# Deeper gather and scatter rings on the pool queue, and residual sums kept in PSUM for the dense and edge paths

A Trainium2 kernel in raw Bass, reviewed for correctness before it was run.

## The reference

~~~python
import numpy as np
import jax
import jax.numpy as jnp
def _softmax(x, axis=-1):
    return jax.nn.softmax(x, axis=axis)
def _gelu(x):
    return jax.nn.gelu(x, approximate=True)
def _silu(x):
    return jax.nn.silu(x)
def _sigmoid(x):
    return jax.nn.sigmoid(x)
def _layernorm(x, axis=-1, eps=1e-05):
    m = jnp.mean(x, axis=axis, keepdims=True)
    v = jnp.var(x, axis=axis, keepdims=True)
    return (x - m) / jnp.sqrt(v + eps)
def _scatter_add(tgt, idx, src, axis=0):
    return tgt.at[idx].add(src)
def _segment_sum(src, seg, n):
    return jax.ops.segment_sum(src, seg, n)
kernel_name = 'mk_gnn_resnorm_d1_gnn_r64_16dd03'
def setup_inputs(seed: int=0):
    np.random.seed(seed)
    _w = jnp.asarray
    def _rec_inputs():
        import jax
        import jax.numpy as jnp
        _gk = jax.random.key(seed)
        x = -0.0001006 + 1 * jax.random.normal(jax.random.fold_in(_gk, 1), (100000, 96), jnp.float32)
        src = jax.random.randint(jax.random.fold_in(_gk, 2), (25000,), 0, 100000, jnp.int32)
        dst = jax.random.randint(jax.random.fold_in(_gk, 3), (25000,), 0, 100000, jnp.int32)
        _o = jnp.argsort(dst, stable=True)
        src = src[_o]
        dst = dst[_o]
        edge_attr_32 = 0.000196303 + 1.00016 * jax.random.normal(jax.random.fold_in(_gk, 11), (25000, 32), jnp.float32)
        return (x, src, dst, edge_attr_32)
    x, src, dst, edge_attr_32 = _rec_inputs()
    def _L0_gnn_setup():
        import jax, jax.numpy as jnp
        import numpy as np
        N, E = (50000, 12500)
        DIN = DOUT = 96
        DE = 32
        def _egnn_conv(x, src, dst, edge_attr, W_msg, W_edge, W_root, b):
            msg = x[src] @ W_msg + edge_attr @ W_edge
            agg = jax.ops.segment_max(msg, dst, num_segments=x.shape[0])
            agg = jnp.where(jnp.isneginf(agg), 0.0, agg)
            return agg + x @ W_root + b
        key = jax.random.key(seed)
        ks = jax.random.split(key, 10)
        rn = lambda k, sh, sc: jax.random.normal(k, sh, jnp.float32) * sc
        return {'X': rn(ks[0], (N, DIN), 1.0), 'edge_index': jax.random.randint(ks[1], (2, E), 0, N, jnp.int32), 'edge_attr': rn(ks[2], (E, DE), 1.0), 'W1_msg': rn(ks[3], (DIN, DOUT), DIN ** (-0.5)), 'W1_edge': rn(ks[4], (DE, DOUT), DE ** (-0.5)), 'W1_root': rn(ks[5], (DIN, DOUT), DIN ** (-0.5)), 'b1': jnp.zeros((DOUT,), jnp.float32), 'W2_msg': rn(ks[6], (DOUT, DOUT), DOUT ** (-0.5)), 'W2_edge': rn(ks[7], (DE, DOUT), DE ** (-0.5)), 'W2_root': rn(ks[8], (DOUT, DOUT), DOUT ** (-0.5)), 'b2': jnp.zeros((DOUT,), jnp.float32)}
    _L0_gnn_all = _L0_gnn_setup()
    _L0_gnn_in = {k: v for k, v in _L0_gnn_all.items() if k in ('W1_msg', 'W1_edge', 'W1_root', 'b1', 'W2_msg', 'W2_edge', 'W2_root', 'b2')}
    del _L0_gnn_all
    return {'x': x, 'src': src, 'dst': dst, 'edge_attr_32': edge_attr_32, 'L0_gnn_W1_msg': _L0_gnn_in['W1_msg'], 'L0_gnn_W1_edge': _L0_gnn_in['W1_edge'], 'L0_gnn_W1_root': _L0_gnn_in['W1_root'], 'L0_gnn_b1': _L0_gnn_in['b1'], 'L0_gnn_W2_msg': _L0_gnn_in['W2_msg'], 'L0_gnn_W2_edge': _L0_gnn_in['W2_edge'], 'L0_gnn_W2_root': _L0_gnn_in['W2_root'], 'L0_gnn_b2': _L0_gnn_in['b2']}
def reference(x, src, dst, edge_attr_32, L0_gnn_W1_msg, L0_gnn_W1_edge, L0_gnn_W1_root, L0_gnn_b1, L0_gnn_W2_msg, L0_gnn_W2_edge, L0_gnn_W2_root, L0_gnn_b2):
    import jax
    import jax.numpy as jnp
    def _L0_gnn_ref(X, edge_index, edge_attr, W1_msg, W1_edge, W1_root, b1, W2_msg, W2_edge, W2_root, b2):
        import jax, jax.numpy as jnp
        import numpy as np
        N, E = (50000, 12500)
        DIN = DOUT = 96
        DE = 32
        def _egnn_conv(x, src, dst, edge_attr, W_msg, W_edge, W_root, b):
            msg = x[src] @ W_msg + edge_attr @ W_edge
            agg = jax.ops.segment_max(msg, dst, num_segments=x.shape[0])
            agg = jnp.where(jnp.isneginf(agg), 0.0, agg)
            return agg + x @ W_root + b
        src, dst = (edge_index[0], edge_index[1])
        c1 = jax.nn.leaky_relu(_egnn_conv(X, src, dst, edge_attr, W1_msg, W1_edge, W1_root, b1))
        c2 = jax.nn.leaky_relu(_egnn_conv(c1, src, dst, edge_attr, W2_msg, W2_edge, W2_root, b2))
        return c2
    edge_index = jnp.stack([src, dst])
    x = _layernorm(x + _L0_gnn_ref(x, edge_index, edge_attr_32, L0_gnn_W1_msg, L0_gnn_W1_edge, L0_gnn_W1_root, L0_gnn_b1, L0_gnn_W2_msg, L0_gnn_W2_edge, L0_gnn_W2_root, L0_gnn_b2), axis=-1)
    return x
_drawn_inputs = setup_inputs
def setup_inputs(seed=0):
    import zlib
    import numpy as np
    out = dict(_drawn_inputs(seed))
    spreads = {'L0_gnn_b1': (0.0, 0.1), 'L0_gnn_b2': (0.0, 0.1)}
    factors = {}
    for name, (base, spread) in spreads.items():
        noise = np.random.default_rng([zlib.crc32(name.encode()), seed]).standard_normal(out[name].shape)
        drawn = base * np.exp(spread * noise) if base else spread * noise
        out[name] = jnp.asarray(drawn.astype(out[name].dtype))
    for name, factor in factors.items():
        out[name] = (out[name] * factor).astype(out[name].dtype)
    return out
~~~

## The kernel before

This version passed the check below.

~~~python
import concourse.bass as bass
from concourse import mybir
from contextlib import ExitStack
P = 128
N, D = 100000, 96
E, DE = 25000, 32
TPC = 4
CH = TPC * P
NCH = -(-E // CH)
EP = NCH * CH
NT = NCH * TPC
J = 8
HJ = J // 2
PN = P * J
NQ = -(-N // PN)
TAIL = (N - (NQ - 1) * PN) // J
R = 4
RD = 8
XR = 4
YR = 4
FAR = 1 << 20
FMAX = 3.4028234663852886e38
EPS = 1e-5
SLOPE = 0.01
ZCOL = 1500
NZ = N * D // (P * ZCOL)
NA = 6
NS = 35
NM = 33
VROWS = 2
AHEAD = 4
OPEN = 2
LAND = 4
CLEARS = 40
assert N * D % (P * ZCOL) == 0 and NZ == NCH + 1 and NQ == 2 * NCH and (N - (NQ - 1) * PN) % J == 0
def spread(count, ticks, first):
    return {t: range(first + t * count // ticks, first + (t + 1) * count // ticks) for t in range(ticks)}
STEPS_A = spread(NA, NCH, 0)
STEPS_S = spread(NS, NCH, NA)
STEPS_B = spread(NM, NCH, NA + NS)
LATE = NA + NS + NM
STEPS_B[NCH] = range(LATE, LATE + 1)
STEPS_B[NCH + 1] = range(LATE + 1, LATE + 2)
STEPS_Z = spread(NZ, CLEARS, 0)
EARLY = {t: t // 6 for t in range(5, 6 * RD, 6)}
def gnn_kernel(nc, x, xt, src, dst, dst_next, dst_row, dst_prev, aside, eat,
               w1m, w1e, w1r, b1, w2m, w2e, w2r, b2, out):
    f32 = mybir.dt.float32
    i32 = mybir.dt.int32
    ALU = mybir.AluOpType
    ACT = mybir.ActivationFunctionType
    table = nc.dram_tensor("agg1_table", (N + EP, D), f32, kind="Internal").ap()
    mask_row = nc.dram_tensor("mask_row", (P, NT), f32, kind="Internal").ap()
    root_keep = nc.dram_tensor("root_keep", (NCH, D, CH), f32, kind="Internal").ap()
    table_z = table[0:N, :].rearrange("n d -> (n d)").rearrange("(k p c) -> k p c", p=P, c=ZCOL)
    mask_c = mask_row.rearrange("p t -> (p t)").rearrange("(c o e) -> c o e", o=1, e=CH)
    x_q = x[0:(NQ - 1) * PN, :].rearrange("(q p j) d -> q p (j d)", p=P, j=J)
    x_tail = x[(NQ - 1) * PN:N, :].rearrange("(p j) d -> p (j d)", j=J)
    out_q = out[0:(NQ - 1) * PN, :].rearrange("(q p j) d -> q p (j d)", p=P, j=J)
    out_tail = out[(NQ - 1) * PN:N, :].rearrange("(p j) d -> p (j d)", j=J)
    ctx = ExitStack()
    with ctx:
        def sb(name, shape, dt=f32):
            return ctx.enter_context(nc.sbuf_tensor(name, shape, dt))
        def pb(name, shape):
            return ctx.enter_context(nc.psum_tensor(name, shape, f32))
        def sem(name):
            return ctx.enter_context(nc.semaphore(name))
        def sems(name, n):
            return [sem(f"{name}{i}") for i in range(n)]
        ident = sb("ident", [P, P])
        wm1 = sb("wm1", [P, D])
        wm2 = sb("wm2", [P, D])
        wr1 = sb("wr1", [D + 1, D])
        wr2 = sb("wr2", [D + 1, D])
        b1c = sb("b1c", [D, 1])
        b1s = sb("b1s", [D, 1])
        epsc = sb("epsc", [P, 1])
        zero = sb("zero", [P, ZCOL])
        src_i = sb("src_i", [P, NT], i32)
        own_i = sb("own_i", [P, NT], i32)
        dst_i = sb("dst_i", [P, NT], i32)
        dst_n = sb("dst_n", [P, NT], i32)
        end_i = sb("end_i", [P, NT], i32)
        pair_i = sb("pair_i", [P, NT], i32)
        aside_i = sb("aside_i", [P, NT], i32)
        aside_d = sb("aside_d", [P, NT])
        eq_c = sb("eq_c", [P, NT])
        row_d = sb("row_d", [P, NT], i32)
        row_p = sb("row_p", [P, NT], i32)
        row_m = sb("row_m", [P, NT])
        g_src = sb("g_src", [P, R, TPC * D])
        g_dst = sb("g_dst", [P, RD, TPC * D])
        xe = sb("xe", [P, R, CH])
        mask = sb("mask", [D, R, CH])
        mx1 = sb("mx1", [D, 2, CH])
        mx2 = sb("mx2", [D, 2, CH])
        rt1 = sb("rt1", [D, R, CH])
        xd = sb("xd", [D, 2, CH])
        c1d = sb("c1d", [D + 1, 2, CH])
        nat = sb("nat", [P, NT, D])
        xtb = sb("xtb", [D + 1, XR, PN])
        xn = sb("xn", [P, XR, J * D])
        c1t = sb("c1t", [D + 1, 2, PN])
        yo = sb("yo", [P, YR, J * D])
        stat = sb("stat", [P, 2, J, 3])
        std = sb("std", [P, 2, J])
        rstd = sb("rstd", [P, 2, J])
        shift = sb("shift", [P, 2, J])
        estat = sb("estat", [P, 2, TPC, 3])
        estd = sb("estd", [P, 2, TPC])
        erstd = sb("erstd", [P, 2, TPC])
        eshift = sb("eshift", [P, 2, TPC])
        ps_1 = pb("ps_1", [P, 2, CH])
        ps_z = pb("ps_z", [P, 2, CH])
        ps_t = pb("ps_t", [P, CH])
        ps_m = pb("ps_m", [P, CH])
        ps_r = pb("ps_r", [P, CH])
        ps_n = pb("ps_n", [P, CH])
        s_const = sem("s_const")
        s_src = sem("s_src")
        s_index = sem("s_index")
        s_ident0 = sem("s_ident0")
        s_ident = sem("s_ident")
        s_epsc = sem("s_epsc")
        s_zero = sem("s_zero")
        s_ones = sem("s_ones")
        s_prep = sem("s_prep")
        s_b1s = sem("s_b1s")
        s_mask_w = sem("s_mask_w")
        s_cleared = sem("s_cleared")
        l_src = sems("l_src", R)
        l_dst = sems("l_dst", RD)
        l_ea = sems("l_ea", R)
        l_mask = sems("l_mask", R)
        l_rt = sems("l_rt", R)
        k_rt = sems("k_rt", R)
        l_xt = sems("l_xt", XR)
        l_xn = sems("l_xn", XR)
        o_st = sems("o_st", YR)
        s_stored = sem("s_stored")
        s_under = sem("s_under")
        sc_t = sems("sc_t", LAND)
        sc_o = sems("sc_o", LAND)
        a_t = sem("a_t")
        a_xe = sem("a_xe")
        a_m = sem("a_m")
        a_scan = sem("a_scan")
        a_r = sem("a_r")
        a_rc = sem("a_rc")
        a_n = sem("a_n")
        a_nc = sem("a_nc")
        b_t = sem("b_t")
        b_z1 = sem("b_z1")
        b_c1 = sem("b_c1")
        b_m = sem("b_m")
        b_scan = sem("b_scan")
        b_own = sem("b_own")
        b_xd = sem("b_xd")
        b_r = sem("b_r")
        b_t1 = sem("b_t1")
        b_c1d = sem("b_c1d")
        b_n = sem("b_n")
        b_nc = sem("b_nc")
        e_u = sem("e_u")
        e_y = sem("e_y")
        e_stats = sem("e_stats")
        e_std = sem("e_std")
        e_rstd = sem("e_rstd")
        e_shift = sem("e_shift")
        e_done = sem("e_done")
        d_1 = sem("d_1")
        d_t1 = sem("d_t1")
        d_c1 = sem("d_c1")
        d_2 = sem("d_2")
        d_r = sem("d_r")
        d_u = sem("d_u")
        d_y = sem("d_y")
        d_stats = sem("d_stats")
        d_std = sem("d_std")
        d_rstd = sem("d_rstd")
        d_shift = sem("d_shift")
        d_done_v = sem("d_done_v")
        d_done_a = sem("d_done_a")
        block = ctx.enter_context(nc.Block())
        def cols(j):
            return slice(j * P, (j + 1) * P)
        def row(j):
            return slice(j * D, (j + 1) * D)
        def half(h):
            return slice(h * CH, (h + 1) * CH)
        def halfrow(h):
            return slice(h * HJ * D, (h + 1) * HJ * D)
        def real(q):
            return 0 <= q < NQ
        def on_vector(q):
            return VROWS if q < NA + NS or q >= LATE else 0
        @block.gpsimd
        def _(pool):
            nc.gpsimd.memset(ident[:, :], 0.0).then_inc(s_ident0, 1)
            pool.wait_ge(s_ident0, 1)
            nc.gpsimd.affine_select(out=ident[:, :], in_=ident[:, :], compare_op=ALU.not_equal,
                                    fill=1.0, base=0, pattern=[[-1, P]],
                                    channel_multiplier=1).then_inc(s_ident, 1)
            def gather(rows, index, c, where, k, landed):
                for r in range(TPC):
                    t = c * TPC + r
                    nc.gpsimd.indirect_dma_start(
                        out=where[:, k, row(r)], out_offset=None, in_=rows,
                        in_offset=bass.IndirectOffsetOnAxis(ap=index[:, t:t + 1], axis=0),
                    ).then_inc(landed[k], 16)
            def scatter(rows, c, landed, rows_done):
                for r in range(TPC):
                    t = c * TPC + r
                    pool.wait_ge(rows_done, c + 1)
                    if t >= OPEN:
                        pool.wait_ge(landed[(t - OPEN) % LAND], 16 * ((t - OPEN) // LAND + 1))
                    nc.gpsimd.indirect_dma_start(
                        out=rows, out_offset=bass.IndirectOffsetOnAxis(ap=end_i[:, t:t + 1], axis=0),
                        in_=nat[:, t, :], in_offset=None).then_inc(landed[t % LAND], 16)
            pool.wait_ge(s_src, 16)
            for c in range(NCH):
                if c >= R:
                    pool.wait_ge(a_t, c - R + 1)
                gather(x, src_i, c, g_src, c % R, l_src)
                if c in EARLY:
                    pool.wait_ge(s_prep, 10)
                    gather(x, own_i, EARLY[c], g_dst, EARLY[c], l_dst)
            pool.wait_ge(s_cleared, 16 * NZ)
            for c in range(NCH):
                scatter(table, c, sc_t, a_nc)
            for k in range(LAND):
                pool.wait_ge(sc_t[k], 16 * ((NT + LAND - 1 - k) // LAND))
            for c in range(NCH):
                e = NCH + c
                if c >= R:
                    pool.wait_ge(b_t, c - R + 1)
                else:
                    pool.wait_ge(a_t, e - R + 1)
                gather(table[0:N, :], src_i, c, g_src, e % R, l_src)
                o = c + AHEAD
                if RD <= o < NCH:
                    pool.wait_ge(e_y, o - RD + 1)
                    gather(x, own_i, o, g_dst, o % RD, l_dst)
            for c in range(NCH):
                last = (c + 1) * TPC - 1
                pool.wait_ge(s_stored, nc.gpsimd.value_load(pair_i[P - 1:P, last:last + 1], min_val=1, max_val=NQ))
                pool.sem_inc(s_under, 1)
                pool.wait_ge(s_under, c + 1)
                scatter(out, c, sc_o, e_done)
            for k in range(LAND):
                pool.wait_ge(sc_o[k], 16 * ((NT + LAND - 1 - k) // LAND))
        @block.sync
        def _(sp):
            sp.dma_start(src_i[:, :], src).then_inc(s_src, 16)
            sp.dma_start(dst_i[:, :], dst).then_inc(s_index, 16)
            sp.dma_start(dst_n[:, :], dst_next).then_inc(s_index, 16)
            sp.dma_start(row_d[:, :], dst_row).then_inc(s_index, 16)
            sp.dma_start(row_p[:, :], dst_prev).then_inc(s_index, 16)
            sp.dma_start(aside_i[:, :], aside).then_inc(s_index, 16)
            for to, of in ((wm1[0:D, :], w1m), (wm1[D:P, :], w1e), (wr1[0:D, :], w1r), (b1c[:, :], b1),
                           (wm2[0:D, :], w2m), (wm2[D:P, :], w2e), (wr2[0:D, :], w2r),
                           (wr1[D:D + 1, :], b1.rearrange("d o -> o d")),
                           (wr2[D:D + 1, :], b2.rearrange("d o -> o d"))):
                sp.dma_start(to, of).then_inc(s_const, 16)
            def load_pair(q):
                if not real(q):
                    return
                k = q % XR
                if q >= XR:
                    sp.wait_ge(d_1, 2 * (q - XR) + 2)
                sp.dma_start(xtb[0:D, k, :], xt[q]).then_inc(l_xt[k], 16)
                if q >= XR:
                    sp.wait_ge(d_y, q - XR + 1)
                if q < NQ - 1:
                    sp.dma_start(xn[:, k, :], x_q[q]).then_inc(l_xn[k], 16)
                else:
                    sp.dma_start(xn[0:TAIL, k, :], x_tail).then_inc(l_xn[k], 16)
            def store_pair(q):
                if not real(q):
                    return
                k = q % YR
                sp.wait_ge(d_done_v, q + 1)
                sp.wait_ge(d_done_a, q + 1)
                if q < NQ - 1:
                    sp.dma_start(out_q[q], yo[:, k, :]).then_inc(o_st[k], 16)
                else:
                    sp.dma_start(out_tail, yo[0:TAIL, k, :]).then_inc(o_st[k], 16)
                if q >= 1:
                    stored(q - 1)
            def stored(q):
                sp.wait_ge(o_st[q % YR], 16 * (q // YR) + 16)
                sp.sem_inc(s_stored, 1)
            def dense(steps):
                for d in steps:
                    load_pair(d + 2)
                    store_pair(d - 3)
            def load_edges(c, e, product_done, scan_done):
                k = e % R
                if c >= R:
                    sp.wait_ge(product_done, c - R + 1)
                    sp.wait_ge(scan_done, c - R + 1)
                sp.dma_start(xe[D:P, k, :], eat[c]).then_inc(l_ea[k], 16)
                sp.dma_start(mask[:, k, :], mask_c[c].to_broadcast([D, CH])).then_inc(l_mask[k], 16)
            def keep_root(c):
                k = c % R
                sp.wait_ge(a_rc, c + 1)
                sp.dma_start(root_keep[c], rt1[:, k, :]).then_inc(k_rt[k], 16)
            load_pair(0)
            load_pair(1)
            sp.wait_ge(s_prep, 10)
            sp.dma_start(mask_row, row_m[:, :]).then_inc(s_mask_w, 16)
            sp.wait_ge(s_mask_w, 16)
            load_edges(0, 0, a_r, a_scan)
            load_edges(1, 1, a_r, a_scan)
            for t in range(NCH):
                if t + 2 < NCH:
                    load_edges(t + 2, t + 2, a_r, a_scan)
                if t >= 1:
                    keep_root(t - 1)
                dense(STEPS_A[t])
            keep_root(NCH - 1)
            for t in range(NCH):
                dense(STEPS_S[t])
            def load_back(c):
                if c >= NCH:
                    return
                k = c % R
                if c >= R:
                    sp.wait_ge(b_c1, c - R + 1)
                sp.dma_start(rt1[:, k, :], root_keep[c]).then_inc(l_rt[k], 16)
                load_edges(c, NCH + c, b_m, b_scan)
            for k in range(R):
                sp.wait_ge(k_rt[k], 16 * ((NCH + R - 1 - k) // R))
            sp.wait_ge(a_r, NCH)
            sp.wait_ge(a_scan, NCH)
            load_back(0)
            load_back(1)
            for t in range(NCH):
                load_back(t + 2)
                dense(STEPS_B[t])
            dense(range(LATE, NQ + 3))
            stored(NQ - 1)
            for k in range(YR):
                sp.wait_ge(o_st[k], 16 * ((NQ + YR - 1 - k) // YR))
        @block.tensor
        def _(pe):
            pe.wait_ge(s_ident, 1)
            pe.wait_ge(s_const, 9 * 16)
            pe.wait_ge(s_ones, 3)
            def forward(rows, done):
                for r in range(TPC):
                    last = nc.tensor.transpose(ps_t[0:D, cols(r)], rows[:, row(r)], ident[:, :])
                last.then_inc(done, 1)
            def product(ps, w, t, done):
                nc.tensor.matmul(ps[0:D, :], w, t, start=True, stop=True).then_inc(done, 1)
            def layer1(q, h):
                if not real(q):
                    return
                k = q % XR
                if h == 0:
                    pe.wait_ge(l_xt[k], 16 * (q // XR) + 16)
                if q >= 1:
                    pe.wait_ge(d_c1, 2 * (q - 1) + h + 1)
                nc.tensor.matmul(ps_1[0:D, h, :], wr1[:, :], xtb[:, k, half(h)],
                                 start=True, stop=True).then_inc(d_1, 1)
            def layer2(q, h):
                if not real(q):
                    return
                pe.wait_ge(d_c1, 2 * q + h + 1)
                if q >= 1:
                    pe.wait_ge(d_u, 2 * (q - 1) + h + 1)
                for j in range(HJ):
                    last = nc.tensor.matmul(ps_z[:, h, row(j)], c1t[:, q % 2, cols(h * HJ + j)], wr2[:, :],
                                            start=True, stop=True)
                last.then_inc(d_2, 1)
            def dense(steps, h):
                for d in steps:
                    layer2(d - 1, h)
                    layer1(d, h)
            def maxima_back(c):
                pe.wait_ge(a_scan, c + 1)
                if c >= 1:
                    pe.wait_ge(a_nc, c)
                for r in range(TPC):
                    last = nc.tensor.transpose(ps_n[:, row(r)], mx1[:, c % 2, cols(r)], ident[0:D, 0:D])
                last.then_inc(a_n, 1)
            for t in range(NCH):
                k = t % R
                pe.wait_ge(l_src[k], 64 * (t // R) + 64)
                if t >= 1:
                    pe.wait_ge(a_xe, t)
                forward(g_src[:, k, :], a_t)
                dense(STEPS_A[t], 0)
                if t >= 1:
                    maxima_back(t - 1)
                pe.wait_ge(l_ea[k], 16 * (t // R) + 16)
                if t >= 1:
                    pe.wait_ge(a_scan, t)
                pe.wait_ge(a_xe, t + 1)
                product(ps_m, wm1[:, :], xe[:, k, :], a_m)
                if t >= 1:
                    pe.wait_ge(a_rc, t)
                product(ps_r, wr1[0:D, :], xe[0:D, k, :], a_r)
                dense(STEPS_A[t], 1)
            maxima_back(NCH - 1)
            for t in range(NCH):
                for h in range(2):
                    dense(STEPS_S[t], h)
            def sums_back(c):
                pe.wait_ge(b_c1d, c + 1)
                pe.wait_ge(b_scan, c + 1)
                if c >= 1:
                    pe.wait_ge(e_u, c)
                else:
                    pe.wait_ge(a_nc, NCH)
                for r in range(TPC):
                    nc.tensor.matmul(ps_n[:, row(r)], c1d[:, c % 2, cols(r)], wr2[:, :], start=True, stop=False)
                    last = nc.tensor.matmul(ps_n[:, row(r)], mx2[:, c % 2, cols(r)], ident[0:D, 0:D],
                                            start=False, stop=True)
                last.then_inc(b_n, 1)
            for c in range(NCH + 1):
                e = NCH + c
                k = e % R
                if c < NCH:
                    pe.wait_ge(l_src[k], 64 * (e // R) + 64)
                    if c >= 1:
                        pe.wait_ge(b_xd, c)
                    else:
                        pe.wait_ge(a_xe, NCH)
                    forward(g_src[:, k, :], b_t)
                    dense(STEPS_B[c], 0)
                else:
                    dense(STEPS_B[c], 0)
                    dense(STEPS_B[c], 1)
                if c >= 1:
                    sums_back(c - 1)
                if c < NCH:
                    pe.wait_ge(l_dst[c % RD], 64 * (c // RD) + 64)
                    pe.wait_ge(b_z1, c + 1)
                    forward(g_dst[:, c % RD, :], b_own)
                    dense(STEPS_B[c], 1)
                    pe.wait_ge(b_c1, c + 1)
                    pe.wait_ge(l_ea[k], 16 * (e // R) + 16)
                    if c >= 1:
                        pe.wait_ge(b_scan, c)
                    else:
                        pe.wait_ge(a_scan, NCH)
                    product(ps_m, wm2[:, :], xe[:, k, :], b_m)
                    pe.wait_ge(b_xd, c + 1)
                    if c >= 1:
                        pe.wait_ge(b_c1d, c)
                    else:
                        pe.wait_ge(a_rc, NCH)
                    nc.tensor.matmul(ps_r[0:D, :], wr1[0:D, :], xd[:, c % 2, :], start=True, stop=False)
                    for r in range(TPC):
                        last = nc.tensor.matmul(ps_r[0:D, cols(r)], nat[:, c * TPC + r, :], ident[:, :],
                                                start=False, stop=r == TPC - 1)
                    last.then_inc(b_r, 1)
            for d in range(LATE + 1, NQ + 1):
                for h in range(2):
                    dense(range(d, d + 1), h)
        @block.scalar
        def _(act):
            act.wait_ge(s_epsc, 1)
            act.wait_ge(s_zero, 1)
            act.wait_ge(s_const, 9 * 16)
            act.wait_ge(s_b1s, 1)
            def clear(i):
                act.dma_start(table_z[i], zero[:, :]).then_inc(s_cleared, 16)
            def copy(to, of, done):
                nc.scalar.activation(to, of, ACT.Copy).then_inc(done, 1)
            def dense_t1(q, h):
                if not real(q):
                    return
                act.wait_ge(d_1, 2 * q + h + 1)
                if q >= 2:
                    act.wait_ge(d_2, 2 * (q - 2) + h + 1)
                nc.scalar.activation(c1t[0:D, q % 2, half(h)], ps_1[0:D, h, :],
                                     ACT.Copy, scale=SLOPE).then_inc(d_t1, 1)
            def dense_r(q, h):
                if not real(q):
                    return
                act.wait_ge(d_2, 2 * q + h + 1)
                if q >= YR and h == 0:
                    act.wait_ge(o_st[q % YR], 16 * (q // YR))
                nc.scalar.activation(yo[:, q % YR, halfrow(h)], ps_z[:, h, 0:HJ * D],
                                     ACT.Relu, scale=1.0 - SLOPE).then_inc(d_r, 1)
            def dense_std(q):
                if not real(q):
                    return
                act.wait_ge(d_stats, q + 1)
                if q >= 2:
                    act.wait_ge(d_rstd, q - 1)
                nc.scalar.activation(std[:, q % 2, :], stat[:, q % 2, :, 2], ACT.Sqrt,
                                     bias=epsc[:, :], scale=1.0 / D).then_inc(d_std, 1)
            def dense_norm(q):
                if not real(q):
                    return
                act.wait_ge(d_shift, q + 1)
                for j in range(on_vector(q), J):
                    last = nc.scalar.activation(yo[:, q % YR, row(j)], yo[:, q % YR, row(j)], ACT.Identity,
                                                bias=shift[:, q % 2, j:j + 1], scale=rstd[:, q % 2, j:j + 1])
                last.then_inc(d_done_a, 1)
            def dense_head(steps):
                for d in steps:
                    dense_std(d - 2)
                    dense_r(d - 1, 0)
                    dense_t1(d, 0)
            def dense_tail(steps):
                for d in steps:
                    dense_r(d - 1, 1)
                    dense_t1(d, 1)
                    dense_norm(d - 2)
            def maxima(c):
                act.wait_ge(a_n, c + 1)
                copy(nat[:, c * TPC:(c + 1) * TPC, :],
                     ps_n[:, 0:TPC * D].rearrange("p (r d) -> p r d", r=TPC), a_nc)
            for t in range(NCH):
                k = t % R
                act.wait_ge(a_t, t + 1)
                if t >= R:
                    act.wait_ge(a_r, t - R + 1)
                copy(xe[0:D, k, :], ps_t[0:D, :], a_xe)
                for i in STEPS_Z.get(t, ()):
                    clear(i)
                dense_head(STEPS_A[t])
                if t >= 1:
                    maxima(t - 1)
                act.wait_ge(a_r, t + 1)
                if t >= R:
                    act.wait_ge(k_rt[k], 16 * (t // R))
                nc.scalar.activation(rt1[:, k, :], ps_r[0:D, :], ACT.Identity, bias=b1c[:, :]).then_inc(a_rc, 1)
                dense_tail(STEPS_A[t])
            maxima(NCH - 1)
            for t in range(NCH):
                dense_head(STEPS_S[t])
                dense_tail(STEPS_S[t])
            def edge_r(c):
                act.wait_ge(b_n, c + 1)
                if c == 0:
                    for k in range(LAND):
                        act.wait_ge(sc_t[k], 16 * ((NT + LAND - 1 - k) // LAND))
                nc.scalar.activation(nat[:, c * TPC:(c + 1) * TPC, :],
                                     ps_n[:, 0:TPC * D].rearrange("p (r d) -> p r d", r=TPC),
                                     ACT.Relu, scale=1.0 - SLOPE).then_inc(b_nc, 1)
            def edge_std(c):
                act.wait_ge(e_stats, c + 1)
                if c >= 2:
                    act.wait_ge(e_rstd, c - 1)
                nc.scalar.activation(estd[:, c % 2, :], estat[:, c % 2, :, 2], ACT.Sqrt,
                                     bias=epsc[:, :], scale=1.0 / D).then_inc(e_std, 1)
            def edge_norm(c):
                act.wait_ge(e_shift, c + 1)
                for r in range(TPC):
                    t = nat[:, c * TPC + r, :]
                    last = nc.scalar.activation(t, t, ACT.Identity, bias=eshift[:, c % 2, r:r + 1],
                                                scale=erstd[:, c % 2, r:r + 1])
                last.then_inc(e_done, 1)
            for c in range(NCH + 2):
                if c >= 2:
                    edge_std(c - 2)
                steps = STEPS_B[c]
                dense_head(steps)
                if 1 <= c <= NCH:
                    edge_r(c - 1)
                if c < NCH:
                    act.wait_ge(b_own, c + 1)
                    if c >= 2:
                        act.wait_ge(b_r, c - 1)
                    copy(xd[:, c % 2, :], ps_t[0:D, :], b_xd)
                if c >= 2:
                    edge_norm(c - 2)
                dense_tail(steps)
                if c < NCH:
                    act.wait_ge(b_r, c + 1)
                    if c >= 2:
                        act.wait_ge(b_n, c - 1)
                    nc.scalar.activation(c1d[0:D, c % 2, :], ps_r[0:D, :], ACT.Identity,
                                         bias=b1s[:, :], scale=SLOPE).then_inc(b_t1, 1)
            for d in range(LATE + 2, NQ + 2):
                dense_head(range(d, d + 1))
                dense_tail(range(d, d + 1))
            act.wait_ge(s_cleared, 16 * NZ)
        @block.vector
        def _(dve):
            V = nc.vector
            V.memset(zero[:, :], 0.0).then_inc(s_zero, 1)
            V.memset(epsc[:, :], EPS).then_inc(s_epsc, 1)
            V.memset(xtb[D:D + 1, :, :], 1.0).then_inc(s_ones, 1)
            V.memset(c1t[D:D + 1, :, :], 1.0).then_inc(s_ones, 1)
            V.memset(c1d[D:D + 1, :, :], 1.0).then_inc(s_ones, 1)
            dve.wait_ge(s_index, 5 * 16)
            V.tensor_tensor(row_m[:, :], row_d[:, :], row_p[:, :], ALU.is_equal).then_inc(s_prep, 1)
            V.tensor_tensor(eq_c[:, :], dst_i[:, :], dst_n[:, :], ALU.is_equal).then_inc(s_prep, 1)
            dve.wait_ge(s_prep, 2)
            V.tensor_scalar(row_m[:, :], row_m[:, :], 2.0, -1.0, ALU.mult, ALU.add).then_inc(s_prep, 1)
            V.tensor_scalar(own_i[:, :], dst_i[:, :], float(N - 1), None, ALU.min).then_inc(s_prep, 1)
            V.tensor_tensor(aside_d[:, :], aside_i[:, :], dst_i[:, :], ALU.subtract).then_inc(s_prep, 1)
            dve.wait_ge(s_prep, 5)
            V.tensor_scalar(row_m[:, :], row_m[:, :], FMAX, None, ALU.mult).then_inc(s_prep, 1)
            V.tensor_tensor(aside_d[:, :], aside_d[:, :], eq_c[:, :], ALU.mult).then_inc(s_prep, 1)
            V.tensor_scalar(pair_i[:, :], own_i[:, :], PN.bit_length() - 1, None,
                            ALU.arith_shift_right).then_inc(s_prep, 1)
            dve.wait_ge(s_prep, 8)
            V.tensor_tensor(end_i[:, :], aside_d[:, :], dst_i[:, :], ALU.add).then_inc(s_prep, 1)
            V.tensor_scalar(pair_i[:, :], pair_i[:, :], 1, None, ALU.add).then_inc(s_prep, 1)
            dve.wait_ge(s_const, 9 * 16)
            V.tensor_scalar(b1s[:, :], b1c[:, :], SLOPE, None, ALU.mult).then_inc(s_b1s, 1)
            def two_rows(t):
                return t.rearrange("p (r d) -> p d r", r=2)
            def scan(c, mx, mk, done):
                if c >= 1:
                    dve.wait_ge(done, c)
                    first = mx[:, (c - 1) % 2, CH - 1:CH]
                else:
                    first = 0.0
                V.tensor_tensor_scan(mx[:, c % 2, :], mask[:, mk, :], ps_m[0:D, :], first,
                                     ALU.min, ALU.max).then_inc(done, 1)
            def dense_rstd(q):
                if not real(q):
                    return
                dve.wait_ge(d_std, q + 1)
                if q >= 2:
                    dve.wait_ge(d_done_a, q - 1)
                    dve.wait_ge(d_done_v, q - 1)
                V.reciprocal(rstd[:, q % 2, :], std[:, q % 2, :]).then_inc(d_rstd, 1)
            def dense_shift(q):
                if not real(q):
                    return
                dve.wait_ge(d_rstd, q + 1)
                V.scalar_tensor_tensor(out=shift[:, q % 2, :], in0=stat[:, q % 2, :, 1], scalar=-1.0,
                                       in1=rstd[:, q % 2, :], op0=ALU.mult, op1=ALU.mult).then_inc(d_shift, 1)
            def dense_u(q, h):
                if not real(q):
                    return
                k = q % XR
                dve.wait_ge(d_r, 2 * q + h + 1)
                if h == 0:
                    dve.wait_ge(l_xn[k], 16 * (q // XR) + 16)
                t = xn[:, k, halfrow(h)]
                V.scalar_tensor_tensor(out=t, in0=ps_z[:, h, 0:HJ * D], scalar=SLOPE, in1=t,
                                       op0=ALU.mult, op1=ALU.add).then_inc(d_u, 1)
            def dense_c1(q, h):
                if not real(q):
                    return
                dve.wait_ge(d_t1, 2 * q + h + 1)
                t = c1t[0:D, q % 2, half(h)]
                V.tensor_tensor(t, ps_1[0:D, h, :], t, ALU.max).then_inc(d_c1, 1)
            def dense_y(q):
                if not real(q):
                    return
                dve.wait_ge(d_u, 2 * q + 2)
                t = yo[:, q % YR, :]
                V.tensor_tensor(t, t, xn[:, q % XR, :], ALU.add).then_inc(d_y, 1)
            def dense_stats(q):
                if not real(q):
                    return
                dve.wait_ge(d_y, q + 1)
                if q >= 2:
                    dve.wait_ge(d_std, q - 1)
                    dve.wait_ge(d_shift, q - 1)
                    dve.wait_ge(d_done_v, q - 1)
                for j in range(0, J, 2):
                    last = V.bn_stats(stat[:, q % 2, j:j + 2, :].rearrange("p r s -> p (r s)"),
                                      two_rows(yo[:, q % YR, j * D:(j + 2) * D]))
                last.then_inc(d_stats, 1)
            def dense_norm(q):
                if not real(q):
                    return
                dve.wait_ge(d_rstd, q + 1)
                for j in range(on_vector(q)):
                    t = yo[:, q % YR, row(j)]
                    last = V.tensor_scalar(t, t, stat[:, q % 2, j, 1:2], rstd[:, q % 2, j:j + 1],
                                           ALU.subtract, ALU.mult)
                if on_vector(q):
                    last.then_inc(d_done_v, 1)
                else:
                    dve.sem_inc(d_done_v, 1)
            def dense_head(steps):
                for d in steps:
                    dense_rstd(d - 2)
                    dense_shift(d - 2)
                    dense_u(d - 1, 0)
                    dense_c1(d, 0)
            def dense_mid(steps):
                for d in steps:
                    dense_u(d - 1, 1)
                    dense_c1(d, 1)
            def dense_tail(steps):
                for d in steps:
                    dense_y(d - 1)
                    dense_stats(d - 1)
                    dense_norm(d - 2)
            for t in range(NCH):
                k = t % R
                dense_head(STEPS_A[t])
                dve.wait_ge(a_m, t + 1)
                dve.wait_ge(l_mask[k], 16 * (t // R) + 16)
                if t >= 2:
                    dve.wait_ge(a_n, t - 1)
                scan(t, mx1, k, a_scan)
                dense_mid(STEPS_A[t])
                dense_tail(STEPS_A[t])
            for t in range(NCH):
                dense_head(STEPS_S[t])
                dense_mid(STEPS_S[t])
                dense_tail(STEPS_S[t])
            def leaky(to, of, done):
                V.scalar_tensor_tensor(out=to, in0=of, scalar=SLOPE, in1=of,
                                       op0=ALU.mult, op1=ALU.max).then_inc(done, 1)
            def edge_scale(c):
                dve.wait_ge(e_std, c + 1)
                if c >= 2:
                    dve.wait_ge(e_done, c - 1)
                V.reciprocal(erstd[:, c % 2, :], estd[:, c % 2, :]).then_inc(e_rstd, 1)
                dve.wait_ge(e_rstd, c + 1)
                V.scalar_tensor_tensor(out=eshift[:, c % 2, :], in0=estat[:, c % 2, :, 1], scalar=-1.0,
                                       in1=erstd[:, c % 2, :], op0=ALU.mult, op1=ALU.mult).then_inc(e_shift, 1)
            def edge_y(c):
                dve.wait_ge(b_nc, c + 1)
                dve.wait_ge(l_dst[c % RD], 64 * (c // RD) + 64)
                u = g_dst[:, c % RD, :]
                V.scalar_tensor_tensor(out=u, in0=ps_n[:, 0:TPC * D], scalar=SLOPE, in1=u,
                                       op0=ALU.mult, op1=ALU.add).then_inc(e_u, 1)
                dve.wait_ge(e_u, c + 1)
                t = nat[:, c * TPC:(c + 1) * TPC, :]
                V.tensor_tensor(t, t, u.rearrange("p (r d) -> p r d", r=TPC), ALU.add).then_inc(e_y, 1)
            def edge_stats(c):
                dve.wait_ge(e_y, c + 1)
                if c >= 2:
                    dve.wait_ge(e_std, c - 1)
                    dve.wait_ge(e_shift, c - 1)
                for r in range(0, TPC, 2):
                    last = V.bn_stats(estat[:, c % 2, r:r + 2, :].rearrange("p r s -> p (r s)"),
                                      nat[:, c * TPC + r:c * TPC + r + 2, :].rearrange("p r d -> p d r"))
                last.then_inc(e_stats, 1)
            for c in range(NCH + 2):
                e = NCH + c
                k = e % R
                steps = STEPS_B[c]
                if c < NCH:
                    dve.wait_ge(b_t, c + 1)
                    dve.wait_ge(l_rt[c % R], 16 * (c // R) + 16)
                    t = rt1[:, c % R, :]
                    V.tensor_tensor(t, ps_t[0:D, :], t, ALU.add).then_inc(b_z1, 1)
                    dve.wait_ge(b_z1, c + 1)
                    if c >= R:
                        dve.wait_ge(b_m, c - R + 1)
                    leaky(xe[0:D, k, :], t, b_c1)
                dense_head(steps)
                if c >= 2:
                    edge_scale(c - 2)
                if 1 <= c <= NCH:
                    edge_y(c - 1)
                    edge_stats(c - 1)
                dense_mid(steps)
                if c < NCH:
                    dve.wait_ge(b_m, c + 1)
                    dve.wait_ge(l_mask[k], 16 * (e // R) + 16)
                    if c >= 2:
                        dve.wait_ge(b_n, c - 1)
                    scan(c, mx2, k, b_scan)
                    dve.wait_ge(b_t1, c + 1)
                    t = c1d[0:D, c % 2, :]
                    V.scalar_tensor_tensor(out=t, in0=ps_r[0:D, :], scalar=b1c[:, :], in1=t,
                                           op0=ALU.add, op1=ALU.max).then_inc(b_c1d, 1)
                dense_tail(steps)
            for d in range(LATE + 2, NQ + 2):
                dense_head(range(d, d + 1))
                dense_mid(range(d, d + 1))
                dense_tail(range(d, d + 1))
def kernel(x, src, dst, edge_attr_32, L0_gnn_W1_msg, L0_gnn_W1_edge, L0_gnn_W1_root, L0_gnn_b1,
           L0_gnn_W2_msg, L0_gnn_W2_edge, L0_gnn_W2_root, L0_gnn_b2):
    import numpy as np
    import concourse.bacc as bacc
    from concourse.bass_utils import run_bass_kernel_spmd
    x = np.ascontiguousarray(x)
    src_p = np.zeros(EP, np.int32)
    src_p[:E] = src
    dst_p = np.full(EP + 2, FAR, np.int32)
    dst_p[0] = -1
    dst_p[1:E + 1] = dst
    xt = np.zeros((NQ * PN, D), np.float32)
    xt[:N] = x
    xt = xt.reshape(NQ, P, J, D).transpose(0, 3, 2, 1).reshape(NQ, D, PN)
    ea = np.zeros((EP, DE), np.float32)
    ea[:E] = edge_attr_32
    column = lambda a: a.reshape(NT, P).T
    arrays = dict(
        x=x, xt=xt, src=column(src_p), dst=column(dst_p[1:EP + 1]), dst_next=column(dst_p[2:EP + 2]),
        dst_row=dst_p[1:EP + 1].reshape(P, NT), dst_prev=dst_p[0:EP].reshape(P, NT),
        aside=column(np.arange(N, N + EP, dtype=np.int32)),
        eat=ea.reshape(NCH, CH, DE).transpose(0, 2, 1),
        w1m=L0_gnn_W1_msg, w1e=L0_gnn_W1_edge, w1r=L0_gnn_W1_root, b1=np.reshape(L0_gnn_b1, (D, 1)),
        w2m=L0_gnn_W2_msg, w2e=L0_gnn_W2_edge, w2r=L0_gnn_W2_root, b2=np.reshape(L0_gnn_b2, (D, 1)))
    nc = bacc.Bacc("TRN2", target_bir_lowering=False, num_devices=1)
    feed, args = {}, {}
    for name, a in arrays.items():
        a = np.ascontiguousarray(a)
        feed[f"in_{name}"] = a
        args[name] = nc.dram_tensor(f"in_{name}", a.shape, mybir.dt.from_np(a.dtype), kind="ExternalInput").ap()
    out = nc.dram_tensor("out_0", (N + EP, D), mybir.dt.float32, kind="ExternalOutput").ap()
    gnn_kernel(nc, **args, out=out)
    return run_bass_kernel_spmd(nc, [feed], core_ids=[0]).results[0]["out_0"][0:N]
~~~

## The change

The change gives the pool queue more room to run ahead. The source-row ring gets its own depth `RS = 6`, the own-row ring grows to `RD = 10` with its early gathers spread over ticks 8 to 44, and scatters run eight deep with one semaphore per open transfer. On the vector engine, `SLOPE * z + x` is now formed in place in the PSUM bank that holds `z`, and the scaled Relu half is added from there. The dense sum is done per half, so each half can follow its own product, and `x` and the own rows are only read. Waits on `d_y`, `d_u`, `e_u` and the ring semaphores are moved to match.

~~~diff
--- before.py
+++ after.py
@@ -14,9 +14,10 @@
 PN = P * J
 NQ = -(-N // PN)
 TAIL = (N - (NQ - 1) * PN) // J
 R = 4
-RD = 8
+RS = 6
+RD = 10
 XR = 4
 YR = 4
 FAR = 1 << 20
 FMAX = 3.4028234663852886e38
@@ -28,10 +29,9 @@
 NS = 35
 NM = 33
 VROWS = 2
 AHEAD = 4
-OPEN = 2
-LAND = 4
+LAND = 8
 CLEARS = 40
 assert N * D % (P * ZCOL) == 0 and NZ == NCH + 1 and NQ == 2 * NCH and (N - (NQ - 1) * PN) % J == 0
 def spread(count, ticks, first):
     return {t: range(first + t * count // ticks, first + (t + 1) * count // ticks) for t in range(ticks)}
@@ -41,9 +41,9 @@
 LATE = NA + NS + NM
 STEPS_B[NCH] = range(LATE, LATE + 1)
 STEPS_B[NCH + 1] = range(LATE + 1, LATE + 2)
 STEPS_Z = spread(NZ, CLEARS, 0)
-EARLY = {t: t // 6 for t in range(5, 6 * RD, 6)}
+EARLY = {t: (t - 8) // 4 for t in range(8, 8 + 4 * RD, 4)}
 def gnn_kernel(nc, x, xt, src, dst, dst_next, dst_row, dst_prev, aside, eat,
                w1m, w1e, w1r, b1, w2m, w2e, w2r, b2, out):
     f32 = mybir.dt.float32
     i32 = mybir.dt.int32
@@ -88,9 +88,9 @@
         eq_c = sb("eq_c", [P, NT])
         row_d = sb("row_d", [P, NT], i32)
         row_p = sb("row_p", [P, NT], i32)
         row_m = sb("row_m", [P, NT])
-        g_src = sb("g_src", [P, R, TPC * D])
+        g_src = sb("g_src", [P, RS, TPC * D])
         g_dst = sb("g_dst", [P, RD, TPC * D])
         xe = sb("xe", [P, R, CH])
         mask = sb("mask", [D, R, CH])
         mx1 = sb("mx1", [D, 2, CH])
@@ -128,9 +128,9 @@
         s_prep = sem("s_prep")
         s_b1s = sem("s_b1s")
         s_mask_w = sem("s_mask_w")
         s_cleared = sem("s_cleared")
-        l_src = sems("l_src", R)
+        l_src = sems("l_src", RS)
         l_dst = sems("l_dst", RD)
         l_ea = sems("l_ea", R)
         l_mask = sems("l_mask", R)
         l_rt = sems("l_rt", R)
@@ -212,18 +212,18 @@
             def scatter(rows, c, landed, rows_done):
                 for r in range(TPC):
                     t = c * TPC + r
                     pool.wait_ge(rows_done, c + 1)
-                    if t >= OPEN:
-                        pool.wait_ge(landed[(t - OPEN) % LAND], 16 * ((t - OPEN) // LAND + 1))
+                    if t >= LAND:
+                        pool.wait_ge(landed[t % LAND], 16 * (t // LAND))
                     nc.gpsimd.indirect_dma_start(
                         out=rows, out_offset=bass.IndirectOffsetOnAxis(ap=end_i[:, t:t + 1], axis=0),
                         in_=nat[:, t, :], in_offset=None).then_inc(landed[t % LAND], 16)
             pool.wait_ge(s_src, 16)
             for c in range(NCH):
-                if c >= R:
-                    pool.wait_ge(a_t, c - R + 1)
-                gather(x, src_i, c, g_src, c % R, l_src)
+                if c >= RS:
+                    pool.wait_ge(a_t, c - RS + 1)
+                gather(x, src_i, c, g_src, c % RS, l_src)
                 if c in EARLY:
                     pool.wait_ge(s_prep, 10)
                     gather(x, own_i, EARLY[c], g_dst, EARLY[c], l_dst)
             pool.wait_ge(s_cleared, 16 * NZ)
@@ -232,13 +232,13 @@
             for k in range(LAND):
                 pool.wait_ge(sc_t[k], 16 * ((NT + LAND - 1 - k) // LAND))
             for c in range(NCH):
                 e = NCH + c
-                if c >= R:
-                    pool.wait_ge(b_t, c - R + 1)
+                if c >= RS:
+                    pool.wait_ge(b_t, c - RS + 1)
                 else:
-                    pool.wait_ge(a_t, e - R + 1)
-                gather(table[0:N, :], src_i, c, g_src, e % R, l_src)
+                    pool.wait_ge(a_t, e - RS + 1)
+                gather(table[0:N, :], src_i, c, g_src, e % RS, l_src)
                 o = c + AHEAD
                 if RD <= o < NCH:
                     pool.wait_ge(e_y, o - RD + 1)
                     gather(x, own_i, o, g_dst, o % RD, l_dst)
@@ -270,9 +270,9 @@
                 if q >= XR:
                     sp.wait_ge(d_1, 2 * (q - XR) + 2)
                 sp.dma_start(xtb[0:D, k, :], xt[q]).then_inc(l_xt[k], 16)
                 if q >= XR:
-                    sp.wait_ge(d_y, q - XR + 1)
+                    sp.wait_ge(d_y, 2 * (q - XR) + 2)
                 if q < NQ - 1:
                     sp.dma_start(xn[:, k, :], x_q[q]).then_inc(l_xn[k], 16)
                 else:
                     sp.dma_start(xn[0:TAIL, k, :], x_tail).then_inc(l_xn[k], 16)
@@ -368,9 +368,9 @@
                 if not real(q):
                     return
                 pe.wait_ge(d_c1, 2 * q + h + 1)
                 if q >= 1:
-                    pe.wait_ge(d_u, 2 * (q - 1) + h + 1)
+                    pe.wait_ge(d_y, 2 * (q - 1) + h + 1)
                 for j in range(HJ):
                     last = nc.tensor.matmul(ps_z[:, h, row(j)], c1t[:, q % 2, cols(h * HJ + j)], wr2[:, :],
                                             start=True, stop=True)
                 last.then_inc(d_2, 1)
@@ -386,12 +386,12 @@
                     last = nc.tensor.transpose(ps_n[:, row(r)], mx1[:, c % 2, cols(r)], ident[0:D, 0:D])
                 last.then_inc(a_n, 1)
             for t in range(NCH):
                 k = t % R
-                pe.wait_ge(l_src[k], 64 * (t // R) + 64)
+                pe.wait_ge(l_src[t % RS], 64 * (t // RS) + 64)
                 if t >= 1:
                     pe.wait_ge(a_xe, t)
-                forward(g_src[:, k, :], a_t)
+                forward(g_src[:, t % RS, :], a_t)
                 dense(STEPS_A[t], 0)
                 if t >= 1:
                     maxima_back(t - 1)
                 pe.wait_ge(l_ea[k], 16 * (t // R) + 16)
@@ -410,9 +410,9 @@
             def sums_back(c):
                 pe.wait_ge(b_c1d, c + 1)
                 pe.wait_ge(b_scan, c + 1)
                 if c >= 1:
-                    pe.wait_ge(e_u, c)
+                    pe.wait_ge(e_y, c)
                 else:
                     pe.wait_ge(a_nc, NCH)
                 for r in range(TPC):
                     nc.tensor.matmul(ps_n[:, row(r)], c1d[:, c % 2, cols(r)], wr2[:, :], start=True, stop=False)
@@ -422,14 +422,14 @@
             for c in range(NCH + 1):
                 e = NCH + c
                 k = e % R
                 if c < NCH:
-                    pe.wait_ge(l_src[k], 64 * (e // R) + 64)
+                    pe.wait_ge(l_src[e % RS], 64 * (e // RS) + 64)
                     if c >= 1:
                         pe.wait_ge(b_xd, c)
                     else:
                         pe.wait_ge(a_xe, NCH)
-                    forward(g_src[:, k, :], b_t)
+                    forward(g_src[:, e % RS, :], b_t)
                     dense(STEPS_B[c], 0)
                 else:
                     dense(STEPS_B[c], 0)
                     dense(STEPS_B[c], 1)
@@ -637,27 +637,27 @@
                 k = q % XR
                 dve.wait_ge(d_r, 2 * q + h + 1)
                 if h == 0:
                     dve.wait_ge(l_xn[k], 16 * (q // XR) + 16)
-                t = xn[:, k, halfrow(h)]
-                V.scalar_tensor_tensor(out=t, in0=ps_z[:, h, 0:HJ * D], scalar=SLOPE, in1=t,
+                t = ps_z[:, h, 0:HJ * D]
+                V.scalar_tensor_tensor(out=t, in0=t, scalar=SLOPE, in1=xn[:, k, halfrow(h)],
                                        op0=ALU.mult, op1=ALU.add).then_inc(d_u, 1)
             def dense_c1(q, h):
                 if not real(q):
                     return
                 dve.wait_ge(d_t1, 2 * q + h + 1)
                 t = c1t[0:D, q % 2, half(h)]
                 V.tensor_tensor(t, ps_1[0:D, h, :], t, ALU.max).then_inc(d_c1, 1)
-            def dense_y(q):
-                if not real(q):
-                    return
-                dve.wait_ge(d_u, 2 * q + 2)
-                t = yo[:, q % YR, :]
-                V.tensor_tensor(t, t, xn[:, q % XR, :], ALU.add).then_inc(d_y, 1)
+            def dense_y(q, h):
+                if not real(q):
+                    return
+                dve.wait_ge(d_u, 2 * q + h + 1)
+                t = yo[:, q % YR, halfrow(h)]
+                V.tensor_tensor(t, ps_z[:, h, 0:HJ * D], t, ALU.add).then_inc(d_y, 1)
             def dense_stats(q):
                 if not real(q):
                     return
-                dve.wait_ge(d_y, q + 1)
+                dve.wait_ge(d_y, 2 * q + 2)
                 if q >= 2:
                     dve.wait_ge(d_std, q - 1)
                     dve.wait_ge(d_shift, q - 1)
                     dve.wait_ge(d_done_v, q - 1)
@@ -682,15 +682,16 @@
                     dense_rstd(d - 2)
                     dense_shift(d - 2)
                     dense_u(d - 1, 0)
                     dense_c1(d, 0)
+                    dense_y(d - 1, 0)
             def dense_mid(steps):
                 for d in steps:
                     dense_u(d - 1, 1)
                     dense_c1(d, 1)
+                    dense_y(d - 1, 1)
             def dense_tail(steps):
                 for d in steps:
-                    dense_y(d - 1)
                     dense_stats(d - 1)
                     dense_norm(d - 2)
             for t in range(NCH):
                 k = t % R
@@ -719,14 +720,14 @@
                                        in1=erstd[:, c % 2, :], op0=ALU.mult, op1=ALU.mult).then_inc(e_shift, 1)
             def edge_y(c):
                 dve.wait_ge(b_nc, c + 1)
                 dve.wait_ge(l_dst[c % RD], 64 * (c // RD) + 64)
-                u = g_dst[:, c % RD, :]
-                V.scalar_tensor_tensor(out=u, in0=ps_n[:, 0:TPC * D], scalar=SLOPE, in1=u,
+                u = ps_n[:, 0:TPC * D]
+                V.scalar_tensor_tensor(out=u, in0=u, scalar=SLOPE, in1=g_dst[:, c % RD, :],
                                        op0=ALU.mult, op1=ALU.add).then_inc(e_u, 1)
                 dve.wait_ge(e_u, c + 1)
                 t = nat[:, c * TPC:(c + 1) * TPC, :]
-                V.tensor_tensor(t, t, u.rearrange("p (r d) -> p r d", r=TPC), ALU.add).then_inc(e_y, 1)
+                V.tensor_tensor(t, u.rearrange("p (r d) -> p r d", r=TPC), t, ALU.add).then_inc(e_y, 1)
             def edge_stats(c):
                 dve.wait_ge(e_y, c + 1)
                 if c >= 2:
                     dve.wait_ge(e_std, c - 1)
~~~

## The check

The check is the build for the chip, then a run in the instruction-level simulator with its race detector on. The run must end, and the outputs must be finite and agree with the reference within bounds. The ways it can end:

A. it passes
B. a data race: two accesses to the same memory (SBUF, PSUM or DRAM) that nothing orders, a PSUM bank conflict among them
C. a semaphore race: a wait that different increments can meet, or an increment or clear that is not ordered with a wait and can change what the wait sees
D. deadlock or hang: instructions wait on each other for ever, whether the build finds the cycle, the simulator stops, or the run times out
E. NaN or inf turns up in an output or on the way
F. wrong values: finite, but they differ from the reference by more than the check allows
G. a read of memory that was never written or still holds another tile's data, or an access out of bounds
H. the build refuses the kernel: no space, an operand or instruction that the hardware rules do not allow, or a check of the builder such as low-precision accumulation
I. the chip stops the program with an error

## The review, before the run

Constants: NCH = 49, NT = 196, NQ = 98. Every tick holds at most one dense step.

**ps_z, one bank per half.** PE writes it in `layer2`, ACT reads it in `dense_r` after `d_2`, and DVE overwrites it in `dense_u` after `d_r >= 2q+h+1`. DVE reads it again in `dense_y` after `d_u >= 2q+h+1`. The next PE write waits `d_y >= 2(q-1)+h+1`. The old `d_u` wait would have let PE overwrite the bank before `dense_y` read it, and it was moved. The chain is serial per bank, so no two engines share one.

**Count of d_y.** It now rises twice per pair, in the order (q,0), (q,1), because head precedes mid and a tick has one step. All three users are rescaled: `load_pair` waits `2 * (q - XR) + 2`, `dense_stats` waits `2 * q + 2`, and `layer2` uses the half count. No `q + 1` form is left.

**xn.** It is now only read. Its reload waits for both halves of `dense_y`, which follow both `dense_u` reads. The tail load fills 84 partitions; the others keep finite rows of pair 93 and are not stored.

**yo.** `dense_y(q, 0)` may run while ACT writes the other half through `dense_r(q, 1)`. The bytes are disjoint. Statistics wait for both halves.

**ps_n and g_dst.** ACT reads ps_n before `b_nc`. DVE rewrites ps_n, waits `e_u`, then reads it into `nat` and raises `e_y`. `sums_back(c)` now waits `e_y >= c`. A refill of a g_dst slot waits `e_y >= o - RD + 1`, which covers the DVE read and, through `b_own`, `b_n` and `b_nc`, the PE read.

**g_src ring.** Gathers and PE both index by the global chunk modulo 6. Each slot visit adds 4 × 16 = 64, against `64 * (e // RS) + 64`. The crossover wait `a_t >= e - RS + 1` asks for 44 to 49, all reachable. `xe` and `mask` still use `k = e % R`.

**Own rows.** `EARLY` has keys 8, 12, …, 44 and values 0 to 9, all below 49. The loop covers o = 10 to 48 for c = 6 to 44. No slot is skipped or filled twice.

**Scatter ring.** Scatter t waits `landed[t % LAND]` for `16 * (t // LAND)`, so one transfer is open per semaphore. The drain asks 25 × 16 for k = 0..3 and 24 × 16 for k = 4..7, which matches 196 = 24·8 + 4. ACT uses the same formula before it rewrites `nat`. Up to eight scatters overlap, but `end_i` is unique: the last edge of a segment takes its node, and every other edge takes its own row at or above N.

**Deadlock.** `layer2(d-1, h)` needs `dense_y(d-2, h)`, which DVE runs in step d-1. The intervening `dense_c1(d-1, h)` needs only PE and ACT work of step d-1. At tick 49, PE finishes step 74 before `sums_back(48)`; that step needs only tick-48 DVE results. Pool's `e_y` wait at iteration c asks for chunk c-6, later than the source prefetch allows it to stall.

**Hardware rules.** Each changed vector instruction has one PSUM tensor input, and PSUM writes are fp32. The PSUM page in the Trainium skill allows both.

**Space.** The tensors sum to about 207,996 bytes per partition, up from 201,852. The SBUF page of the Trainium skill gives roughly 208 KiB usable, 212,992 bytes, leaving about 5 KB. Semaphores come to 114. PSUM stays at eight banks.

**Numerics.** `SLOPE*z + x + (1-SLOPE)*relu(z)` is the same sum in the same association.

The place that deserves the least trust is the SBUF total, followed by eight overlapping scatters into one DRAM tensor; the earlier version already had two open.

Chances: A 90%, B 3%, C 1%, D 2%, E 0.5%, F 1%, G 0.5%, H 1.5%, I 0.5%.

Forecast: A

## The result

The version passed the check. It also gave the right result on a Trainium2 chip.

## Which parts matter

Each of these was run through the same check:

- the change without its part at lines 236 to 372 (from `if c >= R:`) of the kernel before: failed with a data race ("RaceCondition: Single-core race (core 0) / WRITE(xn) without proper synchronization with prior op READ(xn) which is DVE instruction #121, but this WRITE is only synchronized with DVE instructions through #118. The current op is SDMA packets on HWDGE queue of SP (qSPDynamicHW) engines 0,1,2,3,4,5,6,7,8,9,10,11,12,13,14,15 (#183 on engine 0). / Prior Instruction I-13909 : DVE TensorScalarPtr wait:S[l_xn0]>=32 out=[dt.float32@ps_z_set:[[1024, 128], [1, 384]]] in=[dt.float32@ps_z_set:[[1024, 128], [1, 384]], 0.01, dt.float32@xn_set:[[3072, 128], [1, 384]]] o")
- the change without its part at lines 390 to 431 (from `pe.wait_ge(l_src[k], 64 * (t // R) + 64)`) of the kernel before: deadlocked ("DeadlockException: Deadlock detected! / simulate(): machine quiescent with 5 timeline(s) still parked — deadlock: /   core 0 I-10307: parked on SemWait { wait: SyncWait { sync_type: semaphore, id: 174, ant_name: Some("a_t"), wait_mode: sem_ge_imm, wait_value: Some(13), wait_reg: None }, receive_overhead_ns: 4 }")

## Why

Two kinds of change carry the risk: semaphores whose counts changed meaning, and rings whose depth changed on two engines at once.

**d_y and xn.** `dense_y` now runs once per half, so `d_y` rises twice per pair. The reload of xn waits `sp.wait_ge(d_y, 2 * (q - XR) + 2)`, which means both halves of pair q - 4 are summed. Each sum follows its own `dense_u`, the last reader of that half of xn.

The first run left out this line, with the phase-B gather and the `layer2` wait. It ended in a race on xn. The printed reader waits `S[l_xn0]>=32`. Slot 0 and `16 * (q // XR) + 16 = 32` give q = 4, and only h = 0 carries that wait. The next load of slot 0 is pair 8, for which the old line asks only `d_y >= 5`. With two increments per pair, that is met at half 0 of pair 2. The detector agrees: the reader is DVE #121, the write is ordered only through #118.

**ps_z and ps_n.** The banks now hold the partial sum until `dense_y` or `edge_y` reads it. PE therefore waits `pe.wait_ge(d_y, 2 * (q - 1) + h + 1)` and `pe.wait_ge(e_y, c)` before writing again. The old `d_u` wait would let PE write between the two vector instructions. For ps_n the old `e_u` wait would still have been covered: `sums_back(c)` also waits `b_c1d >= c + 1`, which the vector engine raises after `edge_stats(c - 1)` has waited for `e_y >= c`. Before the two vector instructions, `d_r` and `b_nc` end ACT's read. The next product on each column begins with `start=True`, so the vector engine's bytes are not added to.

**The g_src ring.** Pool fills `c % RS`, and PE must wait and read by the same index: `pe.wait_ge(l_src[t % RS], 64 * (t // RS) + 64)`.

The second run left PE on depth 4, with the `e_u` wait restored, and deadlocked. In PE's code, the `l_src` wait of trip t precedes the `forward` that raises `a_t` to t + 1. In Pool's code, the `a_t` wait of chunk c precedes that chunk's gather. After chunks 0 to 17 each slot semaphore holds 3 × 64 = 192. At t = 12 PE asks `l_src[0]` for 64 × 3 + 64 = 256, which only chunk 18 supplies. Before chunk 18 Pool waits `a_t >= 18 - 6 + 1 = 13`, which only PE's trip 12 supplies. The printed wait on `a_t` has value 13. ACT's trip 12 waits for 13 as well, so the line alone does not say which engine I-10307 belongs to.

**Scatters.** `pool.wait_ge(landed[t % LAND], 16 * (t // LAND))` leaves one transfer open per semaphore. The drains ask for 25 × 16 on four and 24 × 16 on four, matching 196 transfers. Overlap is safe because `end_i` names each row once. Among real edges only the last of a segment keeps its node; every other edge takes its own row from N up, and so does every padded one.

**Not settled.** Each run left out several lines and stopped at its first fault. The waits moved from `d_u` and `e_u` to `d_y` and `e_y`, the phase-B gather depth, the larger `RD`, the new `EARLY` and the eight-deep scatters were not run alone. Those rest on the code and on the whole version passing.

## On a chip

By the PSUM page of the Trainium skill, two engines on one bank and quadrant at the same time raise an error on the chip, and the simulator's timing need not be the chip's; the waits in the code forbid that overlap for the in-place sums whatever the timing. The version also gave the right result on a Trainium2 chip, though nothing shown says how many runs that covers.

## The review in hindsight

The forecast was right, and two steps decided it. For `d_y` the review wrote "It now rises twice per pair" and then checked that all three users were rescaled. The first run shows what one unscaled user costs, a race on xn. For the ring it checked that "Gathers and PE both index by the global chunk modulo 6" and matched 64 per visit against the wait. The second run shows the deadlock when PE keeps the old depth.

One weak point is where doubt was placed. The review named the SBUF total and the overlapping scatters as deserving the least trust. The first is arithmetic over declared shapes that it had already done, with about 5 KB left. The two failures shown lie in semaphore counts and ring indices, though both come from versions with lines left out, so they do not show that doubt to be wrong.

The last sentence of its deadlock paragraph is also loose. Pool's `e_y` wait in iteration c asks for `edge_y` of chunk c - 6. That needs PE's trip c - 5, whose source rows Pool issued in an earlier iteration. This closes the point and should have been written out.

## What to carry to other kernels

When an instruction is split so that its semaphore rises more often, list every wait on that semaphore and rescale each one; an old threshold is met early and can leave a race on the buffer it guarded. When a ring changes depth, compare slot index, semaphore index and visit count on both the filling and the draining engine. Work one trip past the first few wraps with real numbers: here the mismatch stopped the machine only at PE's trip 12, against chunk 18.
